# A change to a kernel

A Trainium2 kernel in raw Bass. Each change is traced through the code before it is run; then its result is given, and at the end why.

## The inputs

From the reference program:

~~~python
kernel_name = 'mk_vit_tower_d1_tok_img256_r4_7ea13c'
~~~

The reference program's inputs, by name, type and shape:

~~~text
x: float32 [16, 64, 64, 64]
L0_tok_Wq: float32 [64, 64]
L0_tok_bq: float32 [64]
L0_tok_Wk: float32 [64, 64]
L0_tok_bk: float32 [64]
L0_tok_Wv: float32 [64, 64]
L0_tok_bv: float32 [64]
L0_tok_Wo: float32 [64, 64]
L0_tok_bo: float32 [64]
L0_attn_W_ih: float32 [64, 64]
L0_attn_W_hh: float32 [64, 64]
L0_attn_b_ih: float32 [64]
L0_attn_b_hh: float32 [64]
L0_ffn_W_fx: float32 [64, 512]
L0_ffn_b_fx: float32 [512]
L0_ffn_W_x: float32 [64, 512]
L0_ffn_b_x: float32 [512]
L0_ffn_W_slice: float32 [64, 64]
L0_ffn_b_slice: float32 [64]
L0_ffn_W_q: float32 [64, 64]
L0_ffn_W_k: float32 [64, 64]
L0_ffn_W_v: float32 [64, 64]
L0_ffn_W_out: float32 [512, 64]
L0_ffn_b_out: float32 [64]
L0_ffn_temperature: float32 [1, 8, 1, 1]
~~~

## The kernel

This version passes the check below. Parts that the changes do not touch are left out, as marked.

~~~python
import concourse.bass as bass
from concourse import mybir
from contextlib import ExitStack
def vit_tower_kernel(nc, x, tWq, tbq, tWk, tbk, tWv, tbv, tWo, tbo, W_ih, W_hh, b_ih, b_hh,
                     W_fx, b_fx, W_x, b_x, W_slice, b_slice, W_q, W_k, W_v, W_out, b_out,
                     temperature, out):
    fp32 = mybir.dt.float32
    ALU = mybir.AluOpType
    ACT = mybir.ActivationFunctionType
    AX = mybir.AxisListType
    P = 128
    B, D, HT, WD = x.shape
    GS = 8
    NH = 8
    DH = D // NH
    L = GS * GS
    N = (HT // GS) * (WD // GS)
    PIX = HT * WD
    PAIRS = B // 2
    GROUPS = 8
    CHUNKS = 32
    G = 64
    INNER = NH * D
    XW = P + 2
    AUG = D + 1
    EPS = 1e-5
    Y_ROUNDS = ((0, 3), (3, 6), (6, 8))
# ... lines 28 to 30 left out
    with ctx:
        def sb(name, shape):
            return ctx.enter_context(nc.sbuf_tensor(name, shape, fp32))
        def bank(name, shape):
            return ctx.enter_context(nc.psum_tensor(name, shape, fp32))
# ... lines 36 to 41 stand in the diff
        id_mean = sb("id_mean", [P, D])
        wq_bd = sb("wq_bd", [P, P])
# ... lines 44 to 46 left out
        wr2 = sb("wr2", [D, P])
        tokT = sb("tokT", [P, 384])
# ... lines 49 to 54 stand in the diff
        rnn_b = sb("rnn_b", [P, 1])
        wfx = sb("wfx", [AUG, INNER])
# ... lines 57 to 71 left out
        f_bd = sb("f_bd", [P, 4, 2, D])
        w_logit = sb("w_logit", [AUG, NH, G])
# ... lines 74 to 81 stand in the diff
        qpm = sb("qpm", [P, N, NH])
        U = sb("U", [P, N, 2, NH])
# ... lines 84 to 89 stand in the diff
        Ye = sb("Ye", [P, GROUPS, D])
        Yn = sb("Yn", [P, GROUPS, D])
        rsum = sb("rsum", [P, GROUPS])
        YT = sb("YT", [P, 4 * P])
        Zm = sb("Zm", [P, N, NH])
        ctxs = sb("ctxs", [P, N])
# ... lines 96 to 108 left out
        R = sb("R", [P, D])
# ... lines 110 to 115 left out
        WT = sb("WT", [P, NH, P])
# ... lines 117 to 120 left out
        T = sb("T", [AUG, NH, P])
# ... lines 122 to 127 left out
        M = sb("M", [P, 4, P])
        O = sb("O", [P, D])
        pX = [bank(f"pX{i}", [P, 4, P]) for i in range(2)]
        pK = [bank(f"pK{i}", [P, 512]) for i in range(2)]
        pF = bank("pF", [P, 2, 512])
        pF2 = bank("pF2", [P, 512])
        pG = bank("pG", [P, 512])
# ... lines 135 to 141 stand in the diff
        xn_done xnt_done xnt_saved rnn_done state_done h2t_done h2_done x2n_done x2b_done
        x2t_done x2t_saved r_done
        lg_done lmax_done l_shifted w_exp wsum_done wrec_done wn_done wx_done
        b_done bden_done brec_done bn_done wt_done wt_saved bt_done bt_saved0 bt_saved1
        t_done t_saved0 t_saved1 v_done v_saved0 v_saved1
        a_done amax_done a_shifted a_exp asum_done arec_done an_done
        m_done m_saved o_done o_added stored
        """.split()
        S = {name: ctx.enter_context(nc.semaphore("s_" + name)) for name in SEMS}
        def nth(pair, k=1, per=1):
            return per * pair + k
        def ran(pair):
            return not (isinstance(pair, int) and pair < 0)
        def run_slots(engine, slot):
# ... lines 156 to 159 left out
                    slot(it + j, j, True, True, True)
# ... lines 161 to 167 stand in the diff
        def _(sp):
            def load(p, j):
                if ran(p - 2):
                    sp.wait_ge(S["windowed"], nth(p - 2, 8, 8))
                    sp.sem_inc(S["passed"], 1)
                    sp.wait_ge(S["qsum_done"], nth(p - 2, 8, 8))
                    sp.sem_inc(S["passed"], 1)
                for half, name in enumerate(("x_in0", "x_in1")):
                    if ran(p - 1):
                        sp.wait_ge(S[name], 16 * p)
                        sp.sem_inc(S["passed"], 1)
# ... lines 179 to 182 left out
                sp.sem_inc(S["passed"], 1)
# ... lines 184 to 211 left out
        def _(pool):
# ... lines 213 to 216 left out
            pool.memset(ident[:, :], 0.0).then_inc(S["ident_zero"], 1)
            pool.wait_ge(S["ident_zero"], 1)
            pool.affine_select(out=ident[:, :], in_=ident[:, :], compare_op=ALU.not_equal, fill=1.0,
                               base=0, pattern=[[-1, P]], channel_multiplier=1).then_inc(S["consts"], 1)
            pool.memset(U[:, :, :, :], 0.0).then_inc(S["consts"], 1)
# ... lines 222 to 241 stand in the diff
                for b in range(2):
                    pool.tensor_scalar(WX[:, :, b, :], Wn[:, :, :], mask_img[:, b:b + 1], 1.0,
                                       ALU.mult, ALU.mult).then_inc(S["wx_done"], 1)
            def y_scale(p, r):
                g0, g1 = Y_ROUNDS[r]
                pool.wait_ge(S["y_whole"], nth(p, r + 1, 3))
                pool.wait_ge(S["y_recip"], nth(p, r + 1, 3))
                if r == 0 and ran(p - 1):
# ... lines 250 to 253 left out
            def spread_q(p, j):
# ... lines 255 to 263 left out
                pool.sem_inc(S["passed"], 1)
# ... lines 265 to 268 left out
            def power(p, k):
                pool.wait_ge(S["vpe_done"], nth(p, k + 1, 2))
                pool.tensor_tensor(rstd[:, k:k + 1], vpe[:, k:k + 1], neghalf[:, :], ALU.pow)\
                    .then_inc(S["rstd_done"], 1)
            def mask_p(p):
                pool.wait_ge(S["p_exp"], nth(p))
                if ran(p - 1):
                    pool.wait_ge(S["pt_done"], nth(p - 1, 2, 2))
                pool.sem_inc(S["passed"], 1)
                for gw in range(2):
                    pool.tensor_scalar(Pm[:, :, gw, :], Sc[:, :, :], mask_gw[:, gw:gw + 1], 1.0,
# ... lines 280 to 316 stand in the diff
            pe.wait_ge(S["consts"], 1)
            pe.wait_ge(S["tok_in"], 16 * TOK_LOADS)
            pe.transpose(pK[0][:, 0:P], wq_bd[:, :], ident[:, :])
            pe.transpose(pK[0][:, P:2 * P], wv_bd[:, :], ident[:, :])
            pe.transpose(pK[0][:, 256:320], wo2[:, :], ident[0:D, 0:D])
# ... lines 322 to 327 stand in the diff
                for hp in range(4):
                    pe.transpose(pF[:, 0, 66 * hp:66 * hp + AUG], wfx[:, hp * P:(hp + 1) * P],
                                 ident[0:AUG, 0:AUG])
                    pe.transpose(pF[:, 1, 66 * hp:66 * hp + AUG], wxa[:, hp * P:(hp + 1) * P],
                                 ident[0:AUG, 0:AUG])
                for k, w in enumerate((fq_bd, fk_bd, fv_bd)):
                    last = pe.transpose(pF2[:, k * P:(k + 1) * P], w[:, :], ident[:, :])
                last.then_inc(S["prep_pe"], 1)
# ... lines 336 to 340 left out
                for hp in range(4):
                    last = pe.matmul(pF[0:AUG, 1, hp * P:(hp + 1) * P], wxT[:, hp, 0:AUG], wsl_bd[:, :],
# ... lines 343 to 347 left out
                for hp in range(4):
                    last = pe.matmul(pF[0:AUG, 0, hp * P:(hp + 1) * P], wfxT[:, hp, 0:AUG],
                                     f_bd[:, hp, :, :].rearrange("p a c -> p (a c)"),
                                     start=True, stop=True)
                last.then_inc(S["prep_pe"], 1)
                pe.wait_ge(S["prep_dve"], 3)
                for hp in range(4):
                    last = pe.matmul(pF[0:AUG, hp // 2, (hp % 2) * 132:(hp % 2) * 132 + 132],
                                     wfxT[:, hp, 0:AUG], e_bd[:, hp, :, :].rearrange("p a c -> p (a c)"),
                                     start=True, stop=True)
# ... lines 358 to 371 stand in the diff
                if ran(p - 2):
# ... lines 373 to 378 stand in the diff
                    pe.wait_ge(S["y_whole"], nth(p - 1, 3, 3))
                    pe.wait_ge(S["y_recip"], nth(p - 1, 3, 3))
                pe.matmul(pK[0][:, :], wk_bd[:, :], qpm[:, :, :].rearrange("p w h -> p (w h)"),
                          start=True, stop=True).then_inc(S["u_done"], 1)
# ... lines 383 to 399 stand in the diff
                    pe.wait_ge(S["p_masked"], nth(p, 2, 2))
                for g4 in range(4):
# ... lines 402 to 408 stand in the diff
                if r == 1:
                    pe.wait_ge(S["pt_saved1"], nth(p))
# ... lines 411 to 422 stand in the diff
                for a in range(4):
                    last = pe.transpose(pK[1][:, a * P:(a + 1) * P],
                                        Yn[:, 2 * a:2 * a + 2, :].rearrange("p q d -> p (q d)"), ident[:, :])
                last.then_inc(S["yt_done"], 1)
            def values(p):
                pe.wait_ge(S["yt_saved"], nth(p))
                pe.matmul(pK[1][:, :], wvT, YT[:, :], start=True, stop=True).then_inc(S["z_done"], 1)
            def tokens(p, j):
# ... lines 431 to 437 stand in the diff
                          start=False, stop=True).then_inc(S["tok_done"], 1)
            def transpose_xn(p):
                pe.wait_ge(S["xn_done"], nth(p))
                pe.sem_inc(S["passed"], 1)
                pe.transpose(pG[0:D, 0:P], xn[:, :], ident[:, :]).then_inc(S["xnt_done"], 1)
            def recur(p, j, i):
                if i == 0:
                    pe.wait_ge(S["xnt_saved"], nth(p, 2, 2))
                else:
                    pe.wait_ge(S["state_done"], nth(p, 1, 2))
                pe.matmul(pG[64:128, 0:N], wrT, RX[:, (2 * j + i - 1) % 4, :],
                          start=True, stop=True).then_inc(S["rnn_done"], 1)
            def transpose_h(p, j):
                pe.wait_ge(S["state_done"], nth(p, 2, 2))
                pe.sem_inc(S["passed"], 1)
                pe.transpose(pG[:, 0:D], RX[64:128, 2 * j:2 * j + 2, :].rearrange("p t n -> p (t n)"),
                             ident[64:128, 64:128]).then_inc(S["h2t_done"], 1)
            def transpose_x2(p):
                pe.wait_ge(S["x2n_done"], nth(p))
                pe.sem_inc(S["passed"], 1)
                pe.transpose(pG[0:D, 0:P], x2n[:, :], ident[:, :]).then_inc(S["x2t_done"], 1)
# ... lines 459 to 479 left out
            def transpose_b(p, half):
# ... lines 481 to 485 left out
                for i in range(4):
                    hp, b = 2 * half + i // 2, i % 2
                    last = pe.transpose(dst[0:AUG, i * P:(i + 1) * P], Bn[:, hp, b, 0:AUG], ident[:, :])
                last.then_inc(S["bt_done"], 1)
            def slice_keys(p, half):
# ... lines 491 to 496 left out
                for i in range(4):
                    hp, h2 = 2 * half + i // 2, i % 2
                    last = pe.matmul(dst[0:AUG, i * P:(i + 1) * P], w_qk[:, hp, h2, 0:AUG],
                                     Bt[:, hp, :, h2, :], start=True, stop=True)
                last.then_inc(S["t_done"], 1)
            def slice_values(p):
                pe.wait_ge(S["bt_saved1"], nth(p))
                pe.wait_ge(S["t_saved0"], nth(p))
                for b in range(2):
                    for hp in range(4):
                        last = pe.matmul(pF[:, b, hp * P:(hp + 1) * P], Bt[:, hp, b, :, :].rearrange("p h g -> p (h g)"),
                                         w_vo[:, 2 * hp:2 * hp + 2, :].rearrange("p h c -> p (h c)"),
# ... lines 509 to 514 stand in the diff
                        last = pe.matmul(pF2[64 * b:64 * b + 64, h * G:(h + 1) * G],
                                         T[:, h, 64 * b:64 * b + 64], Bt[:, h // 2, b, h % 2, :],
                                         start=True, stop=True)
                last.then_inc(S["a_done"], 1)
            def weights_times_scores(p):
# ... lines 520 to 522 left out
                for h in range(NH):
                    rows = slice(64 * (h % 2), 64 * (h % 2) + 64)
                    last = pe.matmul(pF[rows, 0, (h // 2) * P:(h // 2 + 1) * P], An[:, h, :], WT[:, h, :],
                                     start=True, stop=True)
                last.then_inc(S["m_done"], 1)
            def project(p):
                pe.wait_ge(S["m_saved"], nth(p))
                for b in range(2):
                    for hp in range(4):
                        last = pe.matmul(pF2[64 * b:64 * b + 64, 0:D], M[:, hp, 64 * b:64 * b + 64],
                                         V[:, b, hp, :], start=(hp == 0), stop=(hp == 3))
# ... lines 534 to 567 stand in the diff
        @block.scalar
        def _(act):
            act.wait_ge(S["zeroed"], 1)
            for b in range(2):
                rows = slice(64 * b, 64 * b + 64)
                act.dma_start(wq_bd[rows, rows], tWq[:, :]).then_inc(S["tok_in"], 16)
                act.dma_start(wk_bd[rows, rows], tWk[:, :]).then_inc(S["tok_in"], 16)
# ... lines 575 to 580 stand in the diff
            act.dma_start(rnn_b2[64:128, 0:1], b_ih.unsqueeze(1)).then_inc(S["tok_in"], 16)
            act.dma_start(rnn_b2[64:128, 1:2], b_hh.unsqueeze(1)).then_inc(S["tok_in"], 16)
            act.dma_start(bo_row[:, :], tbo.partition_broadcast(P)).then_inc(S["tok_in"], 16)
# ... lines 584 to 596 stand in the diff
                if ran(p - 1):
                    act.wait_ge(S["qpm_done"], nth(p - 1))
                act.activation(qp[:, :], pG[:, 0:N], ACT.Identity, bias=bq_col[:, :], scale=1.0 / L)\
                    .then_inc(S["qp_saved"], 1)
            def save_u(p):
                act.wait_ge(S["u_done"], nth(p))
                if ran(p - 1):
                    act.wait_ge(S["s_done"], nth(p - 1, 2, 2))
                for b in range(2):
                    rows = slice(64 * b, 64 * b + 64)
                    act.activation(U[rows, :, b, :], pK[0][rows, :].rearrange("p (w h) -> p w h", h=NH),
                                   ACT.Copy, scale=DH ** -0.5).then_inc(S["u_saved"], 1)
            def half_scores(p, half):
                act.wait_ge(S["s_done"], nth(p, half + 1, 2))
# ... lines 611 to 617 stand in the diff
                act.activation(Sc[:, :, :], Sc[:, :, :], ACT.Exp).then_inc(S["p_exp"], 1)
            def save_pt(p):
                act.wait_ge(S["pt_done"], nth(p, 1, 2))
                if ran(p - 1):
                    act.wait_ge(S["y_done"], nth(p - 1, 3, 3))
                act.activation(PT[:, 0:4, :].rearrange("p g r -> p (g r)"), pK[0][:, :], ACT.Copy)\
                    .then_inc(S["pt_saved0"], 1)
            def half_y(p, r):
                g0, g1 = Y_ROUNDS[r]
                act.wait_ge(S["y_done"], nth(p, r + 1, 3))
                if r == 0 and ran(p - 1):
                    act.wait_ge(S["y_whole"], nth(p - 1, 3, 3))
                src = pK[r % 2][:, 0:(g1 - g0) * XW].rearrange("p (g c) -> p g c", c=XW)
                act.activation(Yt[:, g0:g1, :], src[:, :, 0:D], ACT.Copy, scale=mask_b[:, 0:1])\
                    .then_inc(S["y_half"], 1)
# ... lines 633 to 637 left out
            def save_xnt(p, j):
                act.wait_ge(S["xnt_done"], nth(p))
                if ran(p - 1):
                    act.wait_ge(S["rnn_done"], nth(p - 1, 2, 2))
                for i in range(2):
                    act.activation(RX[0:D, (2 * j + i - 1) % 4, :], pG[0:D, i * N:(i + 1) * N], ACT.Copy)\
                        .then_inc(S["xnt_saved"], 1)
            def state(p, j, i):
                act.wait_ge(S["rnn_done"], nth(p, i + 1, 2))
                act.activation(RX[64:128, 2 * j + i, :], pG[64:128, 0:N], ACT.Tanh,
# ... lines 648 to 655 stand in the diff
                act.activation(W[:, :, :], W[:, :, :], ACT.Exp).then_inc(S["w_exp"], 1)
            def save_wt(p, half):
                act.wait_ge(S["wt_done"], nth(p, half + 1, 2))
                act.activation(WT[:, 4 * half:4 * half + 4, :].rearrange("p h n -> p (h n)"),
                               pF[:, half, :], ACT.Copy).then_inc(S["wt_saved"], 1)
            def save_bt1(p):
                act.wait_ge(S["bt_done"], nth(p, 2, 2))
                act.activation(Bt[:, 2:4, :, :, :].rearrange("p a b h g -> p (a b h g)"), pF[0:AUG, 0, :],
                               ACT.Copy).then_inc(S["bt_saved1"], 1)
            def save_t0(p):
                act.wait_ge(S["t_done"], nth(p, 1, 2))
                act.activation(T[:, 0:4, :].rearrange("p h g -> p (h g)"), pF[0:AUG, 1, :], ACT.Copy)\
                    .then_inc(S["t_saved0"], 1)
            def save_v0(p):
                act.wait_ge(S["v_done"], nth(p))
                act.activation(V[0:64, :, :, :].rearrange("p b a c -> p (b a) c"),
                               pF[0:64, :, :].rearrange("p b (a h c) -> p (b a) h c", a=4, h=2)[:, :, 0, :],
                               ACT.Copy).then_inc(S["v_saved0"], 1)
            def exp_a(p):
                act.wait_ge(S["a_shifted"], nth(p))
                act.activation(A[:, :, :], A[:, :, :], ACT.Exp).then_inc(S["a_exp"], 1)
            def save_m(p):
                act.wait_ge(S["m_done"], nth(p))
                act.activation(M[:, :, :].rearrange("p a n -> p (a n)"), pF[:, 0, :], ACT.Copy)\
# ... lines 680 to 710 stand in the diff
            iv = ident[:, :].rearrange("p (a w c) -> p w a c", a=4, w=2)
# ... lines 712 to 717 stand in the diff
            dve.tensor_reduce(mask_h[:, :], iv, AX.XY, ALU.add).then_inc(S["mask_done"], 1)
            for b in range(2):
                rows = slice(64 * b, 64 * b + 64)
                last = dve.tensor_scalar(id_mean[rows, :], ident[rows, rows], 1.0 / L, None, ALU.mult)
            last.then_inc(S["id_mean_done"], 1)
# ... lines 723 to 731 stand in the diff
            def prepare_slices():
                dve.wait_ge(S["ffn_in"], 16 * FFN_LOADS)
# ... lines 734 to 746 left out
                for h2 in range(2):
                    rows = slice(64 * h2, 64 * h2 + 64)
# ... lines 749 to 761 left out
                for h2 in range(2):
                    rows = slice(64 * h2, 64 * h2 + 64)
# ... lines 764 to 769 left out
                for a in range(2):
                    last = dve.tensor_copy(w_qk[:, 2 * a:2 * a + 2, :, :].rearrange("p a h c -> p (a h c)"),
                                           pF[0:AUG, a, 0:264])
                last.then_inc(S["prep_dve"], 1)
            def window_sums(p, j, i):
                if i == 0:
                    dve.wait_ge(S["x_in0"], nth(p, 16, 16))
                    if ran(p - 1):
                        dve.wait_ge(S["qp_done"], nth(p - 1))
                        dve.wait_ge(S["qtok_done"], nth(p - 1, 2, 2))
                if i == 4:
# ... lines 781 to 791 stand in the diff
                    .then_inc(S["s_whole"], 1)
            def shift_scores(p):
# ... lines 794 to 801 stand in the diff
                if ran(p - 1):
                    dve.wait_ge(S["y_done"], nth(p - 1, 3, 3))
                dve.tensor_copy(PT[:, 4:8, :].rearrange("p g r -> p (g r)"), pK[1][:, :])\
                    .then_inc(S["pt_saved1"], 1)
            def whole_y(p, r):
                g0, g1 = Y_ROUNDS[r]
                dve.wait_ge(S["y_half"], nth(p, r + 1, 3))
                if r == 0 and ran(p - 1):
                    dve.wait_ge(S["y_scaled"], nth(p - 1, 3, 3))
                src = pK[r % 2][:, 0:(g1 - g0) * XW].rearrange("p (g c) -> p g c", c=XW)
# ... lines 812 to 815 left out
            def context(p):
# ... lines 817 to 825 left out
                src = ctxs[:, :].rearrange("p (a h w b) -> p b a w h", a=4, h=4, w=2)
# ... lines 827 to 834 left out
                dve.sem_inc(S["passed"], 1)
# ... lines 836 to 843 left out
            def normed(p):
# ... lines 845 to 847 left out
                dve.tensor_scalar(xn[:, :], H[:, :], mv[:, 0, 0:1], rstd[:, 0:1], ALU.subtract, ALU.mult)\
                    .then_inc(S["xn_done"], 1)
            def residual2(p):
                dve.wait_ge(S["h2t_done"], nth(p))
                if ran(p - 1):
                    dve.wait_ge(S["r_done"], nth(p - 1))
                dve.tensor_tensor(H2[:, :], pG[:, 0:D], H[:, :], ALU.add).then_inc(S["h2_done"], 1)
                dve.wait_ge(S["h2_done"], nth(p))
# ... lines 856 to 864 stand in the diff
                dve.wait_ge(S["lg_done"], nth(p))
                src = pF[:, 0, :].rearrange("p (h g) -> p h g", g=G)
                dve.tensor_reduce(lmax[:, :], src, AX.X, ALU.max).then_inc(S["lmax_done"], 1)
                dve.wait_ge(S["lmax_done"], nth(p))
                dve.tensor_tensor(W[:, :, :], src, lmax[:, :].unsqueeze(2).to_broadcast([P, NH, G]),
                                  ALU.subtract).then_inc(S["l_shifted"], 1)
            def slice_weights(p):
                dve.wait_ge(S["w_exp"], nth(p))
                dve.tensor_reduce(wsum[:, :], W[:, :, :], AX.X, ALU.add).then_inc(S["wsum_done"], 1)
# ... lines 874 to 878 left out
            def slice_means(p):
# ... lines 880 to 891 left out
            def save_bt0(p):
                dve.wait_ge(S["bt_done"], nth(p, 1, 2))
                dve.tensor_copy(Bt[:, 0:2, :, :, :].rearrange("p a b h g -> p (a b h g)"), pF2[0:AUG, :])\
                    .then_inc(S["bt_saved0"], 1)
            def save_t1(p):
                dve.wait_ge(S["t_done"], nth(p, 2, 2))
                dve.tensor_copy(T[:, 4:8, :].rearrange("p h g -> p (h g)"), pF2[0:AUG, :])\
                    .then_inc(S["t_saved1"], 1)
            def save_v1(p):
                dve.wait_ge(S["v_done"], nth(p))
                dve.tensor_copy(V[64:128, :, :, :].rearrange("p b a c -> p (b a) c"),
                                pF[64:128, :, :].rearrange("p b (a h c) -> p (b a) h c", a=4, h=2)[:, :, 1, :])\
                    .then_inc(S["v_saved1"], 1)
            def shift_slices(p):
                dve.wait_ge(S["a_done"], nth(p))
                src = pF2[:, :].rearrange("p (h g) -> p h g", g=G)
# ... lines 908 to 911 left out
            def slice_attention(p):
                dve.wait_ge(S["a_exp"], nth(p))
                dve.tensor_reduce(asum[:, :], A[:, :, :], AX.X, ALU.add).then_inc(S["asum_done"], 1)
# ... lines 915 to 917 left out
                dve.tensor_tensor(An[:, :, :], A[:, :, :], arec[:, :].unsqueeze(2).to_broadcast([P, NH, G]),
                                  ALU.mult).then_inc(S["an_done"], 1)
            def add_out(p):
                dve.wait_ge(S["o_done"], nth(p))
                dve.wait_ge(S["r_done"], nth(p))
# ... lines 923 to 950 stand in the diff
_INS = ["x", "L0_tok_Wq", "L0_tok_bq", "L0_tok_Wk", "L0_tok_bk", "L0_tok_Wv", "L0_tok_bv", "L0_tok_Wo",
# ... lines 952 to 969 left out
~~~

## The check

Each version is built for the chip and then run in the instruction-level simulator with its race detector on. The run must end, and the outputs must be finite and agree with the reference within bounds. A version can fail by a data race, a semaphore race, a deadlock, NaN or inf, wrong values, a read of memory that it has not written, or a refusal by the build. The simulator fills memory that was never written with NaN and refuses most reads of bytes that still belong to an earlier tile.

## Change 1, to the kernel above

~~~diff
--- before.py
+++ after.py
@@ -36,6 +36,8 @@
         ident = sb("ident", [P, P])
         ones = sb("ones", [P, P])
         mask_gw = sb("mask_gw", [P, 2])
+        mask_w = sb("mask_w", [P, 8])
+        mask_bh = sb("mask_bh", [P, 16])
         mask_b = sb("mask_b", [P, 2])
         mask_img = sb("mask_img", [P, 2])
         mask_h = sb("mask_h", [P, NH])
@@ -49,6 +51,8 @@
         wqT, wvT = tokT[:, 0:P], tokT[:, P:2 * P]
         woT, wrT = tokT[:, 256:320], tokT[:, 320:384]
         bq_col = sb("bq_col", [P, 1])
+        bk_col = sb("bk_col", [P, 1])
+        bk_rep = sb("bk_rep", [P, P])
         bv_col = sb("bv_col", [P, 1])
         bo_row = sb("bo_row", [P, D])
         rnn_b2 = sb("rnn_b2", [P, 2])
@@ -74,8 +78,8 @@
         w_qk = sb("w_qk", [AUG, 4, 2, 66])
         w_vo = sb("w_vo", [AUG, NH, D])
         X = sb("X", [P, 2, PIX])
-        Xw = sb("Xw", [P, 4, 8, 2, 8, 8])
-        XT = sb("XT", [P, 2, CHUNKS, XW])
+        Xw = sb("Xw", [P, 2, CHUNKS, P])
+        XT = sb("XT", [P, CHUNKS, XW])
         qsum = sb("qsum", [P, 4, 8, 2])
         qtok = sb("qtok", [P, 2, 2, 4, 2, 8])
         qp = sb("qp", [P, N])
@@ -84,6 +88,10 @@
         St = sb("St", [P, GROUPS, L])
         Sc = sb("Sc", [P, GROUPS, L])
         Smax = sb("Smax", [P, GROUPS])
+        full_max = sb("full_max", [P, GROUPS])
+        shift = sb("shift", [P, GROUPS])
+        kbw = sb("kbw", [P, GROUPS, 8])
+        kb = sb("kb", [P, GROUPS])
         Pm = sb("Pm", [P, GROUPS, 2, L])
         PT = sb("PT", [P, GROUPS, P])
         Yt = sb("Yt", [P, GROUPS, D])
@@ -135,7 +143,7 @@
         SEMS = """
         passed x_in0 x_in1 windowed x2b_ones zeroed ident_zero consts mask_done id_mean_done xt_ones rnn_b_done
         tok_in tokT_done tokT_saved ffn_in temp_done prep_pe prep_dve
-        xt_done xt_saved qsum_done qtok_done qp_done qp_saved qpm_done u_done u_saved
+        xt_done xt_saved qsum_done qtok_done qp_done qp_saved c_done c_masked kb_done bk_rep_done full_max_done shift_done qpm_done u_done u_saved
         s_done s_half s_whole smax_done s_shifted p_exp p_masked
         pt_done pt_saved0 pt_saved1 y_done y_half y_whole y_recip y_scaled yt_done yt_saved
         z_done z_masked ctx_done ctx_placed tok_done h_done stats_done mv_done vpe_done rstd_done
@@ -161,7 +169,7 @@
             slot(PAIRS, 0, False, True, True)
             slot(PAIRS + 1, 1, False, False, True)
         block = ctx.enter_context(nc.Block())
-        TOK_LOADS = 17
+        TOK_LOADS = 19
         FFN_LOADS = 16
         CONSTS = 5
         @block.sync
@@ -222,20 +230,7 @@
             pool.memset(ctxm[:, :, :, :, :, :], 0.0).then_inc(S["consts"], 1)
             pool.memset(e_bd[:, :, :, :], 0.0).then_inc(S["consts"], 1)
             pool.memset(f_bd[:, :, :, :], 0.0).then_inc(S["consts"], 1)
-            pool.wait_ge(S["mask_done"], 4)
-            def by_window(p, j, rows):
-                if 0 in rows and ran(p - 1):
-                    pool.wait_ge(S["s_done"], nth(p - 1, 2, 2))
-                for i in rows:
-                    if i == 0:
-                        pool.wait_ge(S["x_in0"], nth(p, 16, 16))
-                        pool.sem_inc(S["passed"], 1)
-                    if i == 4:
-                        pool.wait_ge(S["x_in1"], nth(p, 16, 16))
-                        pool.sem_inc(S["passed"], 1)
-                    pool.tensor_copy(Xw[:, i // 2, :, i % 2, :, :],
-                                     X[:, j, i * 512:(i + 1) * 512].rearrange("p (r h c) -> p h r c", r=8, h=8))\
-                        .then_inc(S["windowed"], 1)
+            pool.wait_ge(S["mask_done"], 6)
             def wx(p):
                 pool.wait_ge(S["wn_done"], nth(p))
                 pool.sem_inc(S["passed"], 1)
@@ -280,37 +275,23 @@
                                        ALU.mult, ALU.mult).then_inc(S["p_masked"], 1)
             def x2_blocks(p):
                 pool.wait_ge(S["x2n_done"], nth(p))
-                if ran(p - 1):
-                    pool.wait_ge(S["b_done"], nth(p - 1))
                 pool.sem_inc(S["passed"], 1)
                 for b in range(2):
                     pool.tensor_scalar(X2B[:, b, 0:D], x2n[:, :], mask_img[:, b:b + 1], 1.0,
                                        ALU.mult, ALU.mult).then_inc(S["x2b_done"], 1)
                 pool.wait_ge(S["h2_done"], nth(p))
-                if ran(p - 1):
-                    pool.wait_ge(S["o_added"], nth(p - 1))
                 pool.tensor_tensor(R[:, :], H2[:, :], bout_row[:, :], ALU.add).then_inc(S["r_done"], 1)
             def slot(s, j, a, b, d):
-                if a:
-                    by_window(s, j, range(0, 4))
-                if d:
-                    wx(s - 2)
-                if a:
-                    by_window(s, j, range(4, 8))
-                if b:
-                    for r in range(3):
-                        y_scale(s - 1, r)
-                if a:
-                    spread_q(s, j)
-                if b:
-                    power(s - 1, 0)
-                if a:
-                    mask_p(s)
-                if b:
-                    power(s - 1, 1)
-                    if isinstance(s, int) and s == 1:
-                        pool.wait_ge(S["ffn_in"], 16 * FFN_LOADS)
-                    x2_blocks(s - 1)
+                if d: x2_blocks(s - 2)
+                if b: y_scale(s - 1, 0); y_scale(s - 1, 1)
+                if d: wx(s - 2)
+                if b: y_scale(s - 1, 2)
+                if a: spread_q(s, j)
+                if b: power(s - 1, 0)
+                if a: mask_p(s)
+                if b: power(s - 1, 1)
+                if isinstance(s, int) and s == 1:
+                    pool.wait_ge(S["ffn_in"], 16 * FFN_LOADS)
             run_slots(pool, slot)
         @block.tensor
         def _(pe):
@@ -322,6 +303,7 @@
             pe.transpose(pK[0][:, 320:384], wr2[:, :], ident[0:D, 0:D]).then_inc(S["tokT_done"], 1)
             pe.wait_ge(S["tokT_saved"], 1)
             pe.wait_ge(S["id_mean_done"], 1)
+            pe.wait_ge(S["bk_rep_done"], 1)
             pe.wait_ge(S["consts"], CONSTS)
             def prepare_slices():
                 pe.wait_ge(S["ffn_in"], 16 * FFN_LOADS)
@@ -358,14 +340,13 @@
                 last.then_inc(S["prep_pe"], 1)
                 pe.wait_ge(S["prep_dve"], 4)
             def transpose_x(p, j, i):
-                if i % 2 == 0:
-                    pe.wait_ge(S["windowed"], nth(p, i + 2, 8))
-                if i >= 2 or ran(p - 1):
+                if i < 2:
+                    pe.wait_ge(S["s_whole"], nth(p, i + 1, 2))
+                else:
                     pe.wait_ge(S["xt_saved"], nth(p, i - 1, 8))
                 for c in range(4):
                     last = pe.transpose(pX[i % 2][:, c, :],
-                                        Xw[:, i // 2, 4 * (i % 2) + c, :, :, :].rearrange("p w r c -> p (w r c)"),
-                                        ident[:, :])
+                                        Xw[:, j, 4 * i + c, :], ident[:, :])
                 last.then_inc(S["xt_done"], 1)
             def query(p):
                 pe.wait_ge(S["qsum_done"], nth(p, 8, 8))
@@ -373,6 +354,9 @@
                     pe.wait_ge(S["x2t_saved"], nth(p - 2))
                 pe.matmul(pG[:, 0:N], wqT, qsum[:, :, :, :].rearrange("p a h w -> p (a h w)"),
                           start=True, stop=True).then_inc(S["qp_done"], 1)
+            def key_bias(p):
+                pe.wait_ge(S["qp_saved"], nth(p))
+                pe.matmul(pG[:, 0:N], bk_rep[:, :], qp[:, :], start=True, stop=True).then_inc(S["c_done"], 1)
             def keys_for_query(p):
                 pe.wait_ge(S["qpm_done"], nth(p))
                 if ran(p - 1):
@@ -383,17 +367,17 @@
             def scores(p, j, half):
                 if half == 0:
                     pe.wait_ge(S["u_saved"], nth(p, 2, 2))
-                elif ran(p - 1):
-                    pe.wait_ge(S["z_masked"], nth(p - 1))
+                pe.wait_ge(S["windowed"], nth(p, 4 * half + 4, 8))
+                if ran(p - 1):
+                    pe.wait_ge(S["xt_saved"], nth(p - 1, 7 + half, 8))
                 for g4 in range(4):
                     g = 4 * half + g4
                     for c in range(4):
                         gh = 4 * (g % 2) + c
                         k = (g // 2) * 8 + gh
-                        last = pe.matmul(pK[half][32 * c:32 * c + 32, g4 * P:(g4 + 1) * P],
+                        last = pe.matmul(pX[half][32 * c:32 * c + 32, g4, :],
                                          U[:, 2 * k:2 * k + 2, :, :].rearrange("p w b h -> p (w b h)"),
-                                         Xw[:, g // 2, gh, :, :, :].rearrange("p w r c -> p (w r c)"),
-                                         start=True, stop=True)
+                                         Xw[:, j, k, :], start=True, stop=True)
                 last.then_inc(S["s_done"], 1)
             def transpose_p(p, half):
                 if half == 0:
@@ -402,7 +386,7 @@
                     last = pe.transpose(pK[half][:, g4 * P:(g4 + 1) * P],
                                         Pm[:, 4 * half + g4, :, :].rearrange("p w l -> p (w l)"), ident[:, :])
                 last.then_inc(S["pt_done"], 1)
-            def weighted_sum(p, j, r):
+            def weighted_sum(p, r):
                 g0, g1 = Y_ROUNDS[r]
                 if r == 0:
                     pe.wait_ge(S["pt_saved0"], nth(p))
@@ -411,12 +395,12 @@
                 if r == 2:
                     pe.wait_ge(S["y_whole"], nth(p, 1, 3))
                     pe.wait_ge(S["y_recip"], nth(p, 1, 3))
-                pe.wait_ge(S["xt_saved"], nth(p, 8, 8))
+                pe.wait_ge(S["xt_saved"], nth(p, g1, 8))
                 for g in range(g0, g1):
                     for c in range(4):
                         last = pe.matmul(pK[r % 2][32 * c:32 * c + 32, (g - g0) * XW:(g - g0 + 1) * XW],
                                          PT[:, g, 32 * c:32 * c + 32],
-                                         XT[:, j, 4 * g + c, :], start=True, stop=True)
+                                         XT[:, 4 * g + c, :], start=True, stop=True)
                 last.then_inc(S["y_done"], 1)
             def transpose_y(p):
                 pe.wait_ge(S["y_scaled"], nth(p, 3, 3))
@@ -431,7 +415,7 @@
                 pe.wait_ge(S["ctx_placed"], nth(p, 4, 4))
                 pe.wait_ge(S["qtok_done"], nth(p, 2, 2))
                 if not (isinstance(p, int) and p + 1 >= PAIRS):
-                    pe.wait_ge(S["qp_saved"], nth(p + 1))
+                    pe.wait_ge(S["c_masked"], nth(p + 1))
                 pe.matmul(pG[:, 0:D], ctxm[:, :, :, :, :, :].rearrange("p b a w q h -> p (b a w q h)"), woT,
                           start=True, stop=False)
                 pe.matmul(pG[:, 0:D], qtok[:, j, :, :, :, :].rearrange("p b a w h -> p (b a w h)"), id_mean[:, :],
@@ -509,6 +493,7 @@
                                          start=True, stop=True)
                 last.then_inc(S["v_done"], 1)
             def slice_scores(p):
+                pe.wait_ge(S["t_saved0"], nth(p))
                 pe.wait_ge(S["t_saved1"], nth(p))
                 for h in range(NH):
                     for b in range(2):
@@ -534,34 +519,34 @@
                 last.then_inc(S["o_done"], 1)
             def slot(s, j, a, b, d):
                 k = 1 - j
+                if b: transpose_x(s - 1, k, 0); transpose_x(s - 1, k, 1)
+                if b: transpose_p(s - 1, 0); transpose_p(s - 1, 1)
+                if d: transpose_x2(s - 2)
+                if b: transpose_x(s - 1, k, 2); transpose_x(s - 1, k, 3)
                 if d: logits(s - 2)
-                if b: transpose_p(s - 1, 0); transpose_p(s - 1, 1)
-                if a: transpose_x(s, j, 0); transpose_x(s, j, 1)
-                if b: weighted_sum(s - 1, k, 0)
+                if b: weighted_sum(s - 1, 0); transpose_x(s - 1, k, 4); transpose_x(s - 1, k, 5)
+                if b: weighted_sum(s - 1, 1); transpose_x(s - 1, k, 6); transpose_x(s - 1, k, 7)
+                if a: query(s)
+                if b: weighted_sum(s - 1, 2)
+                if a: key_bias(s)
                 if d: slice_sums(s - 2)
-                if b: weighted_sum(s - 1, k, 1)
-                if a: transpose_x(s, j, 2); transpose_x(s, j, 3)
-                if b: weighted_sum(s - 1, k, 2)
-                if d: transpose_w(s - 2, 0); transpose_w(s - 2, 1)
-                if a: query(s)
-                if d: transpose_b(s - 2, 0); transpose_b(s - 2, 1)
                 if b: transpose_y(s - 1)
-                if a: transpose_x(s, j, 4); keys_for_query(s)
-                if d: slice_keys(s - 2, 0)
+                if d: transpose_w(s - 2, 0)
+                if a: keys_for_query(s)
+                if d: transpose_w(s - 2, 1); transpose_b(s - 2, 0); transpose_b(s - 2, 1)
                 if b: values(s - 1)
-                if d: slice_keys(s - 2, 1); slice_values(s - 2)
+                if d: slice_keys(s - 2, 0); slice_keys(s - 2, 1)
                 if b: tokens(s - 1, k)
-                if a: transpose_x(s, j, 5)
                 if d: slice_scores(s - 2)
                 if a: scores(s, j, 0)
                 if b: transpose_xn(s - 1)
-                if a: transpose_x(s, j, 6); scores(s, j, 1)
+                if d: slice_values(s - 2)
                 if b: recur(s - 1, k, 0)
+                if a: scores(s, j, 1)
+                if b: recur(s - 1, k, 1)
                 if d: weights_times_scores(s - 2)
-                if a: transpose_x(s, j, 7)
-                if b: recur(s - 1, k, 1)
+                if b: transpose_h(s - 1, k)
                 if d: project(s - 2)
-                if b: transpose_h(s - 1, k); transpose_x2(s - 1)
                 if isinstance(s, int) and s == 0:
                     prepare_slices()
             run_slots(pe, slot)
@@ -575,6 +560,7 @@
                 act.dma_start(wv_bd[rows, rows], tWv[:, :]).then_inc(S["tok_in"], 16)
                 act.dma_start(wo2[:, rows], tWo[:, :]).then_inc(S["tok_in"], 16)
                 act.dma_start(bq_col[rows, :], tbq.unsqueeze(1)).then_inc(S["tok_in"], 16)
+                act.dma_start(bk_col[rows, :], tbk.unsqueeze(1)).then_inc(S["tok_in"], 16)
                 act.dma_start(bv_col[rows, :], tbv.unsqueeze(1)).then_inc(S["tok_in"], 16)
             act.dma_start(wr2[:, 0:64], W_ih[:, :]).then_inc(S["tok_in"], 16)
             act.dma_start(wr2[:, 64:128], W_hh[:, :]).then_inc(S["tok_in"], 16)
@@ -584,13 +570,23 @@
             act.wait_ge(S["tok_in"], 16 * TOK_LOADS)
             act.wait_ge(S["consts"], CONSTS)
             act.wait_ge(S["rnn_b_done"], 1)
-            act.wait_ge(S["mask_done"], 4)
+            act.wait_ge(S["mask_done"], 6)
             act.wait_ge(S["xt_ones"], 1)
-            def save_xt(p, j, i):
+            def by_window(p, j, rows):
+                for i in rows:
+                    if i % 4 == 0:
+                        act.wait_ge(S[("x_in0", "x_in1")[i // 4]], nth(p, 16, 16))
+                    if i == 0 and ran(p - 2):
+                        act.wait_ge(S["xt_done"], nth(p - 2, 8, 8))
+                    w = Xw[:, j, 8 * (i // 2):8 * (i // 2) + 8, 64 * (i % 2):64 * (i % 2) + 64]
+                    act.activation(w.rearrange("p h (r c) -> p h r c", c=8),
+                                   X[:, j, i * 512:(i + 1) * 512].rearrange("p (r h c) -> p h r c", r=8, h=8),
+                                   ACT.Copy).then_inc(S["windowed"], 1)
+            def save_xt(p, i):
                 act.wait_ge(S["xt_done"], nth(p, i + 1, 8))
-                if i == 0 and ran(p - 2):
-                    act.wait_ge(S["y_done"], nth(p - 2, 3, 3))
-                act.activation(XT[:, j, 4 * i:4 * i + 4, 0:P], pX[i % 2][:, :, :], ACT.Copy)\
+                if i == 0 and ran(p - 1):
+                    act.wait_ge(S["y_done"], nth(p - 1, 3, 3))
+                act.activation(XT[:, 4 * i:4 * i + 4, 0:P], pX[i % 2][:, :, :], ACT.Copy)\
                     .then_inc(S["xt_saved"], 1)
             def save_qp(p):
                 act.wait_ge(S["qp_done"], nth(p))
@@ -611,7 +607,7 @@
                 if half == 0 and ran(p - 1):
                     act.wait_ge(S["s_whole"], nth(p - 1, 2, 2))
                 act.activation(St[:, 4 * half:4 * half + 4, :],
-                               pK[half][:, :].rearrange("p (g w l) -> p g w l", g=4, w=2)[:, :, 0, :],
+                               pX[half][:, :, 0:L],
                                ACT.Copy, scale=mask_gw[:, 0:1]).then_inc(S["s_half"], 1)
             def exp_p(p):
                 act.wait_ge(S["s_shifted"], nth(p))
@@ -648,8 +644,6 @@
                                bias=rnn_b[64:128, :]).then_inc(S["state_done"], 1)
             def save_x2t(p):
                 act.wait_ge(S["x2t_done"], nth(p))
-                if ran(p - 1):
-                    act.wait_ge(S["lg_done"], nth(p - 1))
                 act.activation(X2T[0:D, :], pG[0:D, 0:P], ACT.Copy).then_inc(S["x2t_saved"], 1)
             def exp_w(p):
                 act.wait_ge(S["l_shifted"], nth(p))
@@ -680,31 +674,33 @@
                     .then_inc(S["m_saved"], 1)
             def slot(s, j, a, b, d):
                 k = 1 - j
+                if b: save_xt(s - 1, 0); save_xt(s - 1, 1); save_pt(s - 1)
+                if d: save_x2t(s - 2)
+                if b: save_xt(s - 1, 2); save_xt(s - 1, 3)
+                if a: by_window(s, j, (0, 1))
+                if b: half_y(s - 1, 0); save_xt(s - 1, 4); save_xt(s - 1, 5)
                 if d: exp_w(s - 2)
-                if b: save_pt(s - 1)
-                if a: save_xt(s, j, 0); save_xt(s, j, 1)
-                if b: half_y(s - 1, 0); half_y(s - 1, 1)
-                if a: save_xt(s, j, 2); save_xt(s, j, 3)
+                if b: half_y(s - 1, 1); save_xt(s - 1, 6); save_xt(s - 1, 7)
+                if a: save_qp(s)
                 if b: half_y(s - 1, 2)
-                if d: save_wt(s - 2, 0); save_wt(s - 2, 1)
-                if a: save_qp(s)
-                if d: save_bt1(s - 2)
+                if a: by_window(s, j, (2, 3, 4, 5))
                 if b: save_yt(s - 1)
-                if a: save_xt(s, j, 4); save_u(s)
-                if d: save_t0(s - 2); save_v0(s - 2)
-                if a: save_xt(s, j, 5)
-                if d: exp_a(s - 2)
+                if d: save_wt(s - 2, 0)
+                if a: save_u(s)
+                if d: save_wt(s - 2, 1); save_bt1(s - 2); save_t0(s - 2)
+                if a: by_window(s, j, (6, 7))
                 if a: half_scores(s, 0)
                 if b: save_xnt(s - 1, k)
-                if a: save_xt(s, j, 6); half_scores(s, 1)
+                if d: exp_a(s - 2); save_v0(s - 2)
                 if b: state(s - 1, k, 0)
+                if a: half_scores(s, 1)
+                if b: state(s - 1, k, 1)
                 if d: save_m(s - 2)
-                if a: save_xt(s, j, 7); exp_p(s)
-                if b: state(s - 1, k, 1); save_x2t(s - 1)
+                if a: exp_p(s)
             run_slots(act, slot)
         @block.vector
         def _(dve):
-            dve.memset(XT[:, :, :, P:XW], 1.0)
+            dve.memset(XT[:, :, P:XW], 1.0)
             dve.memset(X2T[D:AUG, :], 1.0)
             dve.memset(RX[64:128, 3, :], 0.0).then_inc(S["xt_ones"], 1)
             dve.wait_ge(S["consts"], 1)
@@ -712,6 +708,10 @@
             dve.tensor_reduce(mask_gw[:, :], iv, AX.XY, ALU.add).then_inc(S["mask_done"], 1)
             iv = ident[:, :].rearrange("p (a b c) -> p b a c", a=8, b=2)
             dve.tensor_reduce(mask_b[:, :], iv, AX.XY, ALU.add).then_inc(S["mask_done"], 1)
+            iv = ident[:, :].rearrange("p (w c) -> p w c", w=8)
+            dve.tensor_reduce(mask_w[:, :], iv, AX.X, ALU.add).then_inc(S["mask_done"], 1)
+            iv = ident[:, :].rearrange("p (b c) -> p b c", b=16)
+            dve.tensor_reduce(mask_bh[:, :], iv, AX.X, ALU.add).then_inc(S["mask_done"], 1)
             iv = ident[:, :].rearrange("p (b c) -> p b c", b=2)
             dve.tensor_reduce(mask_img[:, :], iv, AX.X, ALU.add).then_inc(S["mask_done"], 1)
             iv = ident[:, :].rearrange("p (b h c) -> p h b c", b=2, h=NH)
@@ -723,9 +723,13 @@
             dve.wait_ge(S["tok_in"], 16 * TOK_LOADS)
             dve.tensor_tensor(rnn_b[64:128, :], rnn_b2[64:128, 0:1], rnn_b2[64:128, 1:2], ALU.add)\
                 .then_inc(S["rnn_b_done"], 1)
+            dve.wait_ge(S["mask_done"], 6)
+            dve.tensor_scalar(bk_rep[:, :].rearrange("p (w m) -> p w m", w=8),
+                              mask_bh[:, :].unsqueeze(1).to_broadcast([P, 8, 16]), bk_col[:, :],
+                              DH ** -0.5, ALU.mult, ALU.mult).then_inc(S["bk_rep_done"], 1)
             dve.wait_ge(S["tokT_done"], 1)
             dve.tensor_copy(tokT[:, :], pK[0][:, 0:384]).then_inc(S["tokT_saved"], 1)
-            dve.wait_ge(S["mask_done"], 4)
+            dve.wait_ge(S["mask_done"], 6)
             for b in range(2):
                 dve.tensor_copy(X2B[:, b, D:66], mask_img[:, b:b + 1].to_broadcast([P, 2])).then_inc(S["x2b_ones"], 1)
             dve.wait_ge(S["consts"], CONSTS)
@@ -781,11 +785,18 @@
                     dve.wait_ge(S["x_in1"], nth(p, 16, 16))
                 src = X[:, j, i * 512:(i + 1) * 512].rearrange("p (r h c) -> p h r c", r=8, h=8)
                 dve.tensor_reduce(qsum[:, i // 2, :, i % 2], src, AX.XY, ALU.add).then_inc(S["qsum_done"], 1)
+            def key_bias(p):
+                dve.wait_ge(S["c_done"], nth(p))
+                dve.tensor_tensor(kbw[:, :, :], pG[:, 0:N].rearrange("p (g w) -> p g w", w=8),
+                                  mask_w[:, :].unsqueeze(1).to_broadcast([P, GROUPS, 8]), ALU.mult)\
+                    .then_inc(S["c_masked"], 1)
+                dve.wait_ge(S["c_masked"], nth(p))
+                dve.tensor_reduce(kb[:, :], kbw[:, :, :], AX.X, ALU.add).then_inc(S["kb_done"], 1)
             def whole_scores(p, half):
                 dve.wait_ge(S["s_half"], nth(p, half + 1, 2))
                 if half == 0 and ran(p - 1):
                     dve.wait_ge(S["p_masked"], nth(p - 1, 2, 2))
-                src = pK[half][:, :].rearrange("p (g w l) -> p g w l", g=4, w=2)[:, :, 1, :]
+                src = pX[half][:, :, L:2 * L]
                 rows = slice(4 * half, 4 * half + 4)
                 dve.scalar_tensor_tensor(out=Sc[:, rows, :], in0=src, scalar=mask_gw[:, 1:2],
                                          in1=St[:, rows, :], op0=ALU.mult, op1=ALU.add)\
@@ -794,8 +805,12 @@
                 dve.wait_ge(S["s_whole"], nth(p, 2, 2))
                 dve.tensor_reduce(Smax[:, :], Sc[:, :, :], AX.X, ALU.max).then_inc(S["smax_done"], 1)
                 dve.wait_ge(S["smax_done"], nth(p))
+                dve.tensor_tensor(full_max[:, :], Smax[:, :], kb[:, :], ALU.add).then_inc(S["full_max_done"], 1)
+                dve.wait_ge(S["full_max_done"], nth(p))
+                dve.tensor_tensor(shift[:, :], full_max[:, :], kb[:, :], ALU.subtract).then_inc(S["shift_done"], 1)
+                dve.wait_ge(S["shift_done"], nth(p))
                 dve.tensor_tensor(Sc[:, :, :], Sc[:, :, :],
-                                  Smax[:, :].unsqueeze(2).to_broadcast([P, GROUPS, L]), ALU.subtract)\
+                                  shift[:, :].unsqueeze(2).to_broadcast([P, GROUPS, L]), ALU.subtract)\
                     .then_inc(S["s_shifted"], 1)
             def save_pt(p):
                 dve.wait_ge(S["pt_done"], nth(p, 2, 2))
@@ -856,9 +871,6 @@
                 norm(p, 1, H2)
             def normed2(p):
                 dve.wait_ge(S["rstd_done"], nth(p, 2, 2))
-                if ran(p - 1):
-                    dve.wait_ge(S["x2t_done"], nth(p - 1))
-                    dve.wait_ge(S["x2b_done"], nth(p - 1, 2, 2))
                 dve.tensor_scalar(x2n[:, :], H2[:, :], mv[:, 1, 0:1], rstd[:, 1:2], ALU.subtract, ALU.mult)\
                     .then_inc(S["x2n_done"], 1)
             def shift_logits(p):
@@ -923,28 +935,29 @@
                 dve.wait_ge(S["stored"], 16 * p + 16)
                 dve.tensor_tensor(O[:, :], pF2[:, 0:D], R[:, :], ALU.add).then_inc(S["o_added"], 1)
             def slot(s, j, a, b, d):
-                k = 1 - j
-                if d: shift_logits(s - 2)
+                if d: normed2(s - 2)
                 if b: save_pt(s - 1)
-                if d: slice_weights(s - 2)
                 if a:
                     for i in range(4): window_sums(s, j, i)
+                if d: shift_logits(s - 2)
                 if b: whole_y(s - 1, 0)
-                if d: slice_means(s - 2)
-                if b: whole_y(s - 1, 1)
                 if a:
                     for i in range(4, 8): window_sums(s, j, i)
-                if b: whole_y(s - 1, 2)
-                if d: save_bt0(s - 2)
+                if d: slice_weights(s - 2)
+                if b: whole_y(s - 1, 1); whole_y(s - 1, 2)
+                if a: key_bias(s)
+                if d: slice_means(s - 2); save_bt0(s - 2)
                 if b: context(s - 1)
-                if d: save_t1(s - 2); save_v1(s - 2)
+                if d: save_t1(s - 2)
                 if b: residual(s - 1)
                 if d: shift_slices(s - 2)
                 if b: normed(s - 1)
-                if d: slice_attention(s - 2)
-                if a: whole_scores(s, 0); whole_scores(s, 1); shift_scores(s)
+                if a: whole_scores(s, 0)
+                if d: slice_attention(s - 2); save_v1(s - 2)
+                if a: whole_scores(s, 1)
+                if b: residual2(s - 1)
+                if a: shift_scores(s)
                 if d: add_out(s - 2)
-                if b: residual2(s - 1); normed2(s - 1)
                 if isinstance(s, int) and s == 0:
                     prepare_slices()
             run_slots(dve, slot)
~~~

### Trace

1. Hunks in order.
- New SBUF: mask_w, mask_bh, bk_col, bk_rep, full_max, shift, kbw, kb.
- Xw becomes [P,2,32,128], double buffered. XT becomes [P,32,130], single buffered.
- Six semaphores are added. TOK_LOADS goes 17 to 19, and mask_done waits go 4 to 6.
- Pool: by_window leaves; x2_blocks moves one slot later and loses its b_done and o_added waits; slot order changes.
- PE: bk_rep_done wait; transpose_x moves to the b phase; key_bias is new in pG; scores move from pK to pX; weighted_sum waits on partial xt_saved; tokens waits c_masked; slice_scores gains t_saved0; slot order changes.
- ACT: bk_col loads, by_window, save_xt on one XT, half_scores from pX; save_x2t loses lg_done; slot order changes.
- DVE: masks, bk_rep, key_bias, new shift; normed2 loses two waits; slot order changes.

2. Setup counts. Loads inside `for b in range(2)` grow by one each, so 17+2=19. mask_done increments are gw, b, w, bh, img and h, which is 6. bk_col is filled on both halves before DVE passes `tok_in`. bk_rep is [P,8,16] into 128 columns, with a pointer scalar and an immediate in SBUF, legal on DVE. PE waits `bk_rep_done`.

3. Space. Xw goes 16384 to 32768 bytes per partition and XT goes 33280 to 16640, a net of -256. The new small tensors add about 1 KiB. No space concern.

4. Key bias indices. mask_bh[p,m] is 1 for p//8==m, so output row 16w+m of the matmul holds scaled q·bk of (b,h)=m. A scores row is 32c+16w+8b+h, hence 16(2c+w)+m. The window of group g is 2k+w with k=8(g//2)+4(g%2)+c, giving 8g+2c+w. mask_w picks w'=2c+w in `(g w)`, the same window. The shift is (Smax+kb)-kb, close to Smax and constant along the softmax row, so it cancels. Values stand.

5. Xw layout. by_window i writes k=8(i//2)..+7, columns 64(i%2)..+63. For i=3: k 8..15, columns 64..127. transpose_x reads 4i+c, the same k as the old (i//2, 4(i%2)+c). scores half 0 uses k 0..15, windows i=0..3, and waits windowed 4; half 1 waits 8. Overwriting slot j waits `xt_done` of p-2 at 8, and PE issues scores(p-2) before those transposes. The Trainium skill's TensorE page says MATMULs start and complete in program order, so the score reads are also done.

6. pX banks. Does scores(p) overwrite an unsaved transpose? Half 0 waits xt_saved(p-1) 7, covering i=6 in bank 0; half 1 waits 8, covering i=7. In reverse, transpose_x i=0 waits s_whole 1 and i=1 waits 2; s_whole follows `s_half`, so both readers are finished. For i=2..7 the wait i-1 covers save i-2. No bank collision.

7. XT single. save_xt 0 waits y_done(p-1) 3. Round 0 needs chunks 0..11 and waits 3; round 1 waits 6; round 2 waits 8. PE has issued transposes to 3, 5 and 7 by then, and ACT saves them in matching order.

8. pK after scores left it. The removed wait is z_masked(p-1), guarding pK[1]. The next writer is transpose_p(p,1), in slot p+1. tokens(p-1), in slot p on PE, waits `ctx_placed` 4, which follows the masking of Z. pK[0]: keys_for_query waits y_whole(p-1) 3, and transpose_p(p,0) comes after PE waited u_saved 2 in scores(p). Both covered.

9. pG chain. x2n_done(p-2) follows h2_done, so transpose_x2 may write. query waits `x2t_saved`. key_bias waits qp_saved. tokens(p) waits `c_masked` of p+1, after DVE's only pG read there. In the last slot no query exists; logits(s-2) needs X2T before tokens, though its waits lie in left-out lines. qp overwrite: save_qp(p+1) waits qp_done(p+1), issued after key_bias(p) on PE.

10. kb in shift_scores has no wait on kb_done. Is this a same-engine stale read? The kb reduce precedes the Smax reduce on DVE, and `dve.wait_ge(S["smax_done"], nth(p))` stands before the read. VectorE's queue is strict FIFO and many DVE operations intervene, so the completion of the later reduce covers the earlier one. The kbw read is guarded by c_masked, full_max by full_max_done, shift by shift_done.

11. Removed waits on x2n, X2B, R and X2T. normed2(s-2) in slot s follows add_out(s-3) on DVE, which waited o_done and r_done of s-3. o_done is after transpose_x2 and slice_sums on PE; r_done is after the x2b operations on Pool. x2_blocks(s-2) waits x2n_done(s-2), issued after add_out(s-3) read R. X2T is rewritten after x2t_done(p), which PE issues after logits(p-1). H2 is rewritten by residual2(s-1) after normed2(s-2) and r_done(s-2). The first x2_blocks is in slot 2, after Pool's ffn_in wait at the end of slot 1.

12. pF with slice_scores ahead of slice_values. Reads of T now wait t_saved0 and t_saved1. slice_values waits bt_saved1 and t_saved0, covering both pF banks. weights_times_scores overwrites pF bank 0 and must follow save_v0 and save_v1, which now come after exp_a and slice_attention. Its three lines 520 to 522 are left out, so this place stays undecided.

13. Deadlock walk, middle slot.
- DVE normed2 → PE transpose_x2 → ACT save_x2t → logits → DVE shift_logits → ACT exp_w → DVE slice_weights → Pool wx, placed after y_scale 1; whole_y 1 needs half_y 1, which follows exp_w. No cycle.
- query needs qsum 8, before slice_weights on DVE; save_qp follows save_xt 7; PE key_bias follows; DVE key_bias comes after whole_y 2, whose half_y 2 follows save_qp.
- spread_q follows y_scale 2; keys_for_query follows transpose_y.
- scores 0 needs windowed 4, from ACT before save_yt; scores 1 needs 8, from ACT before half_scores 0.
- recur 0, half_scores 1, state 1, weights_times_scores, save_m, residual2, shift_scores, exp_p, mask_p, power 1 run forward.
- Slot 0 has only the a phase, and x_in loads wait windowed(p-2). The last two slots drop phase a, and their waits refer to past pairs.

14. Weighing. No printed line gives a failure. The riskiest new access is single-buffered XT and the shared pX banks, closed by `act.wait_ge(S["y_done"], nth(p - 1, 3, 3))` and `pe.wait_ge(S["xt_saved"], nth(p - 1, 7 + half, 8))`. What remains is the unseen guard of pF before weights_times_scores. The forecast is that the version will pass.

Verdict before the run: it passes the check (chance of passing: 82 in 100).

### Result

The version passed the check.

## Why change 1 passed

A near version failed with a data race:

~~~text
RaceCondition: Single-core race (core 0)
READ(T) without proper synchronization with prior op WRITE(T) which is Activation instruction #92, but this READ is only synchronized with Activation instructions through #91.
Prior Instruction I-1741 : ACT Activation wait:S[s_t_done]>=R[Activation_tmp_1724] out=[dt.float32@T_set:[[1024, 65], [1, 512]]] in=[dt.float32@pF_set+512:[[1024, 65], [1, 512]], 0, 1, 0] func=ActivationFunctionType.Copy  update:S[s_t_saved0]++1
[cut]
~~~

From that version to this one:

~~~diff
--- before.py
+++ after.py
@@ -494,4 +494,5 @@
                 last.then_inc(S["v_done"], 1)
             def slice_scores(p):
+                pe.wait_ge(S["t_saved0"], nth(p))
                 pe.wait_ge(S["t_saved1"], nth(p))
                 for h in range(NH):
~~~

The easiest place to break is the new order on PE: `slice_scores(s - 2)` is now issued before `slice_values(s - 2)`. `slice_scores` reads `T[:, h, 64 * b:64 * b + 64]` for all eight heads. ACT writes heads 0 to 3 in `save_t0` and increments `t_saved0`; DVE writes heads 4 to 7 in `save_t1` and increments `t_saved1`. In the earlier kernel, `slice_values` came first on PE and had already waited for `t_saved0`, so the single `t_saved1` wait in `slice_scores` was enough. The reorder takes that cover away, and `pe.wait_ge(S["t_saved0"], nth(p))` puts it back.

The near version lacks only that line. Its message names the pair: a READ of T against the WRITE by Activation instruction #92, I-1741, while the read is synchronized only through #91. I-1741 waits on `s_t_done`, reads `pF_set+512`, writes 512 columns of T and updates `s_t_saved0`, which is the copy in `save_t0`. The reader, not named by instruction, is likely the first matmul of `slice_scores`.

The deciding rule comes from the code and the message: a wait on DVE's semaphore for one half of T orders nothing about ACT's write of the other half.

On a chip. No chip run of this version is shown, and a pass in the simulator leaves that open.

The trace in hindsight. The forecast was right. Step 12 decided the place that the near version broke: it noted "slice_scores ahead of slice_values" and that "Reads of T now wait t_saved0 and t_saved1". Step 14 nevertheless ranked XT and the pX banks as riskiest.

Step 10 is false where it says "many DVE operations intervene". In slot 0 only the two `whole_scores` operations and the Smax reduce stand between the kb reduce and the first read of kb. Its closure stands on the `smax_done` wait and DVE's strict FIFO.

Step 12 left the pF guard of `weights_times_scores` open because its waits are in left-out lines, and step 9 noted the left-out waits of `logits`. The pass settles both for the simulator only.

To carry over. When calls on one engine are reordered, list the semaphore waits that the later call used to inherit from the earlier one. Where two engines write two parts of a tensor and one reader reads both parts, check that the reader has waited for both.
